# A change to a kernel

A Trainium2 kernel in raw Bass. Each change is traced through the code before it is run; then its result is given, and at the end why.

## The inputs

From the reference program:

~~~python
kernel_name = 'mk_metaformer_d2_conv_nchw128_r2_4f5443'
~~~

The reference program's inputs, by name, type and shape:

~~~text
x: float32 [16, 64, 36, 100]
L0_conv_w_d: float32 [64, 64, 1, 9]
L0_conv_w_u: float32 [64, 64, 1, 9]
L0_conv_w_r: float32 [64, 64, 9, 1]
L0_conv_w_l: float32 [64, 64, 9, 1]
L0_ffn_gate_w: float32 [32, 64]
L0_ffn_gate_b: float32 [32]
L0_ffn_weight1: float32 [32, 65, 256]
L0_ffn_weight2: float32 [32, 257, 64]
L1_conv_w_d: float32 [64, 64, 1, 9]
L1_conv_w_u: float32 [64, 64, 1, 9]
L1_conv_w_r: float32 [64, 64, 9, 1]
L1_conv_w_l: float32 [64, 64, 9, 1]
L1_ffn_W: float32 [64, 64]
L1_ffn_V: float32 [64, 64]
L1_ffn_gamma: float32 [64]
L1_ffn_beta: float32 [64]
~~~

## The kernel

This version passes the check below. Parts that the changes do not touch are left out, as marked.

~~~python
import concourse.bass as bass
from concourse import mybir
from contextlib import ExitStack
B, C, H, W = 16, 64, 36, 100
HB = B // 2
S = H * W
HP, WP = H // 2, W // 2
SLOT = S // 2
HALF = (HB + 1) * SLOT
KT = 9
OFFS = (0, -2, -1, 1, 2)
NO = len(OFFS)
CH_ROWS = 4
CH = CH_ROWS * W
NCH = H // CH_ROWS
RING = 3
E, D1, HID, D2, TOPK = 32, C + 1, 256, 257, 8
NG = 4
TC = 120
NTC = S // TC
SEG = 30
BODY = 4
EPS_C, EPS_T, EPS_BN = 1e-6, 1e-5, 1e-5
def metaformer(nc, x, conv_w, gate_w, gate_b, weight1, weight2, rnn_w, rnn_v, gamma, beta, out, t_dram, x1_dram, x2_dram):
    fp32 = mybir.dt.float32
    ALU = mybir.AluOpType
    ACT = mybir.ActivationFunctionType
    ds = bass.ds
    with ExitStack() as ctx:
        def sb(name, shape):
            return ctx.enter_context(nc.sbuf_tensor(name, shape, fp32))
        def sem(name):
            return ctx.enter_context(nc.semaphore(name))
        img = sb("img", [128, 2 * HALF])
        xl = sb("xl", [128, 2 * S])
        ring = sb("ring", [128, RING * CH])
        sq = sb("sq", [128, 2 * CH])
        rstd = sb("rstd", [128, 2 * CH])
        taps = sb("taps", [128, 4 * NO * 128])
        tt = sb("tt", [TC, 2 * 384])
        pooled = sb("pooled", [D1, B * E])
        ident = sb("ident", [128, 128])
        centre = sb("centre", [128, 128])
        average = sb("average", [128, 128])
        gate = sb("gate", [128, 2 * 128])
        gbias = sb("gbias", [128, 1])
        top8 = sb("top8", [128, TOPK])
        stat = sb("stat", [128, 8])
        lhg = sb("lhg", [128, 2 * 128])
        graw = sb("graw", [E, C])
        vt = sb("vt", [64, 64])
        wraw_r = sb("wraw_r", [64, 128])
        wbd = sb("wbd", [128, 128])
        gb = sb("gb", [64, 2])
        bns = sb("bns", [128, NG * 2 * NCH * 6])
        bnm = sb("bnm", [128, 16])
        brow = sb("brow", [1, 64])
        fold = sb("fold", [128, 128])
        warm = sb("warm", [1, 1])
        eps = sb("eps", [128, 5])
        ones = sb("ones", [1, SEG * B])
        PS = [ctx.enter_context(nc.psum_tensor(f"ps{i}", [128, 512], fp32)) for i in range(8)]
        def half(buf, h):
            return buf[h * 64:(h + 1) * 64]
        wraw = xl[:, 0:2 * C * KT]
        wt = xl[0:64, 2 * C * KT:2 * C * KT + 2 * KT * 128].rearrange("p (a k s o) -> p a k s o", a=2, k=KT, s=2)
        lh = xl[:, S:S + 2 * NG * 128]
        hidden = xl[:, S + 1024:S + 2048]
        outt = xl[0:64, S + 2048:S + 2560]
        yb = xl[0:64, 0:BODY * SEG * B].rearrange("p (s b t) -> p s b t", s=BODY, b=B)
        x2b = xl[0:64, 1920:3840].rearrange("p (b t) -> p b t", b=B)
        ob = xl[0:64, 3840:5760].rearrange("p (b t) -> p b t", b=B)
        wsc = [xl[:, 5760 + h * 64:5824 + h * 64] for h in range(2)]
        wrow = xl[0:64, 5888:5952]
        slots = img[:, :].rearrange("p (z b t) -> p z b t", z=2, b=HB + 1)
        def w1_at(e):
            z, b = [(0, 1), (0, 3), (0, 5), (0, 7), (0, 8)][e // 7]
            return slots[0:D1, z, b, (e % 7) * HID:(e % 7 + 1) * HID]
        def w2_at(c, e):
            return slots[:, 1, 1 + 2 * (2 * c + e // 16), (e % 16) * C:(e % 16 + 1) * C]
        def b2_at(e, n=1):
            if e < 16:
                return slots[0:1, 1, 8, e * C:(e + n) * C]
            return xl[0:1, S + 2560 + (e - 16) * C:S + 2560 + (e - 16 + n) * C]
        setup_dma, consts, gate_t, gate_ready = sem("setup_dma"), sem("consts"), sem("gate_t"), sem("gate_ready")
        centre_ready = sem("centre_ready")
        wdma, wtr, wcp, taps_ready = ([sem(f"{n}{l}") for l in range(2)] for n in ("wdma", "wtr", "wcp", "taps_ready"))
        class Norm:
            def __init__(self, n):
                self.loaded = [sem(f"{n}_loaded{r}") for r in range(RING)]
                self.stored = [sem(f"{n}_stored{r}") for r in range(RING)]
                self.copied = sem(f"{n}_copied")
                self.summed = sem(f"{n}_summed")
                self.centred = sem(f"{n}_centred")
                self.squared = sem(f"{n}_squared")
                self.var = sem(f"{n}_var")
                self.std = sem(f"{n}_std")
                self.rstd = sem(f"{n}_rstd")
                self.normed = sem(f"{n}_normed")
                self.mixed = sem(f"{n}_mixed")
                self.taken = sem(f"{n}_taken")
        ln = [Norm(f"ln{i}") for i in range(4)]
# ... lines 103 to 107 left out
        prob_saved = sem("prob_saved")
        transposed, pool_mm, pool_read = sem("transposed"), sem("pool_mm"), sem("pool_read")
        tt_ready = [sem(f"tt_ready{j}") for j in range(2)]
        ew_dma, hid_mm, hid_act, eo_mm, outt_ready, lh_zero, lh_tr, lh_ready, lhg_ready = (
            sem(n) for n in ("ew_dma", "hid_mm", "hid_act", "eo_mm", "outt_ready", "lh_zero", "lh_tr", "lh_ready", "lhg_ready"))
        rdma, rnn_t, rnn_w_ready, bn_pe, bn_dve, bn_step, rnn_ready = (
            sem(n) for n in ("rdma", "rnn_t", "rnn_w_ready", "bn_pe", "bn_dve", "bn_step", "rnn_ready"))
# ... lines 115 to 117 left out
        step_mm, step_y, seg_done, x2_in, added, out_st = (
            sem(n) for n in ("step_mm", "step_y", "seg_done", "x2_in", "added", "out_st"))
        STEPS = [H - 1, H - 2, W - 1, W - 2]
        LINES0 = [1, H, 2 * H - 1, 2 * H + W - 2]
        STEPS0 = [0, H - 1, 2 * H - 3, 2 * H + W - 4]
        LINES = 2 * H + 2 * W - 4
        assert LINES == LINES0[3] + STEPS[3]
        def nat(t):
            v = t if len(t.shape) == 3 else t.rearrange("b c h w -> b c (h w)")
            return [v[h * HB:(h + 1) * HB].rearrange("b c t -> c b t") for h in range(2)]
        def nat_all(t):
            return t.rearrange("b c t -> c b t")
        def rows_view(p, h):
            return img[p[0]:p[1], h * HALF:(h + 1) * HALF].rearrange("p (b r j) -> p b r j", r=H, j=WP)
        def cols_view(p, h):
            return img[p[0]:p[1], h * HALF:(h + 1) * HALF].rearrange("p (b r j) -> p b r j", r=W, j=HP)
        LOW, HIGH, ALL = (0, 64), (64, 128), (0, 128)
        SIDE = (LOW, HIGH)
# ... lines 136 to 141 left out
        SRC = [nat(x), nat(x), nat(t_dram), nat(x1_dram)]
        DST = [None, nat(t_dram), nat(x1_dram), nat(x2_dram)]
        EPS = [EPS_C, EPS_T, EPS_C, EPS_T]
        N2 = 2 * NCH
        PER = N2 // RING
        def unit(i, g, v):
            return 2 * g + v if i != 2 else g * -2 + (HB - 1 - v)
        def token_pieces(k):
            a, b = k * CH, (k + 1) * CH
            if b <= SLOT:
                return [(0, 0, a, CH)]
            if a >= SLOT:
                return [(0, 1, a - SLOT, CH)]
            return [(0, 0, a, SLOT - a), (SLOT - a, 1, 0, b - SLOT)]
        def slot_tokens(z, b, a, m):
            return slots[:, z, ds(b, 1), a:a + m].rearrange("p b t -> p (b t)")
        def whole(b):
            return slots[:, :, ds(b, 1), :].rearrange("p z b t -> p z (b t)")
        spare = slots[:, :, HB, :]
        def own(eng):
            eng.sem_inc(passed, 1)
        NIT = S // (BODY * SEG)
        HIT = NIT // 2
# ... lines 165 to 196 left out
        def sp_taps(sp, l):
            for q in range(4):
                sp.dma_start(half(wraw, q % 2)[:, (q // 2) * C * KT:(q // 2 + 1) * C * KT],
                             conv_w[4 * l + q].rearrange("o i a b -> o (i a b)")).then_inc(wdma[l], 16)
        @block.sync
        def _(sp):
            sp.dma_start(graw[:, :], gate_w).then_inc(setup_dma, 16)
            for q in range(4):
                sp.dma_start(gbias[q * E:(q + 1) * E, :], gate_b.rearrange("(e a) -> e a", a=1)).then_inc(setup_dma, 16)
            sp_taps(sp, 0)
            sp.dma_start(wraw_r[:, 0:64], rnn_w).then_inc(rdma, 16)
            sp.dma_start(wraw_r[:, 64:128], rnn_v).then_inc(rdma, 16)
            sp.dma_start(gb[:, 0:1], gamma.rearrange("(e a) -> e a", a=1)).then_inc(rdma, 16)
            sp.dma_start(gb[:, 1:2], beta.rearrange("(e a) -> e a", a=1)).then_inc(rdma, 16)
            sp_norm(sp, 0)
            sp_norm(sp, 1)
            sp.wait_ge(pool_read, NG)
            sp.wait_ge(prob_saved, NG)
            for e0 in range(0, E, 7):
                n = min(7, E - e0)
                z, b = [(0, 1), (0, 3), (0, 5), (0, 7), (0, 8)][e0 // 7]
                sp.dma_start(slots[0:D1, z, b, 0:n * HID].rearrange("p (e h) -> p e h", e=n),
                             weight1[e0:e0 + n].rearrange("e d h -> d e h")).then_inc(ew_dma, 16)
            for c in range(2):
                for e0 in (0, 16):
                    sp.dma_start(slots[:, 1, 1 + 2 * (2 * c + e0 // 16), 0:16 * C].rearrange("p (e o) -> p e o", e=16),
                                 weight2[e0:e0 + 16, c * 128:(c + 1) * 128, :].rearrange("e p o -> p e o")).then_inc(ew_dma, 16)
            for e0 in (0, 16):
                sp.dma_start(b2_at(e0, 16).rearrange("p (e o) -> p e o", e=16),
                             weight2[e0:e0 + 16, HID:D2, :].rearrange("e p o -> p e o")).then_inc(ew_dma, 16)
            sp_taps(sp, 1)
            sp_norm(sp, 2)
            sp_norm(sp, 3)
            sp.wait_ge(rnn_ready, 1)
            with sp.Fori(0, NIT) as i:
                sp.dma_start(x2b, nat_all(x2_dram)[:, :, ds(i * (BODY * SEG), BODY * SEG)]).then_inc(x2_in, 16)
                sp.wait_ge(added, i * BODY + 2 * BODY)
                sp.dma_start(nat_all(out.rearrange("b c h w -> b c (h w)"))[:, :, ds(i * (BODY * SEG), BODY * SEG)],
                             ob).then_inc(out_st, 16)
            sp.wait_ge(out_st, 16 * (NIT + 1))
        @block.gpsimd
        def _(pool):
            done = [0]
            def alone(ins):
                done[0] += 1
                ins.then_inc(pool_done, 1)
                pool.wait_ge(pool_done, done[0])
            for buf, value in ((ident, 0.0), (average, 0.0), (fold, 0.0), (gate, 0.0), (wbd, 0.0), (taps, 0.0), (ones, 1.0),
                               (pooled, 1.0)):
                alone(pool.memset(buf[:, :], value))
            for n, value in enumerate(EPS + [EPS_BN]):
                alone(pool.memset(eps[:, n:n + 1], value))
            for h in range(2):
                alone(pool.memset(half(average, h)[:, h * 64:(h + 1) * 64], 1.0 / C))
            for base in (0, 64, -64):
                alone(pool.affine_select(out=fold[:, :], in_=fold[:, :], compare_op=ALU.not_equal, fill=0.5, base=base,
                                         pattern=[[-1, 128]], channel_multiplier=1))
            pool.affine_select(out=ident[:, :], in_=ident[:, :], compare_op=ALU.not_equal, fill=1.0, base=0,
                               pattern=[[-1, 128]], channel_multiplier=1).then_inc(consts, 1)
            with pool.Fori(0, NG) as g:
                pool.wait_ge(prob_ready, g + 1)
                own(pool)
                pool.tensor_copy(whole(2 * g), spare).then_inc(prob_saved, 1)
            pool.wait_ge(pool_read, NG)
            pool.wait_ge(prob_saved, NG)
            pool.memset(lh, 0.0).then_inc(lh_zero, 1)
            pool.wait_ge(lh_ready, 1)
            pool.tensor_copy(lhg[:, :], lh[:, (NG - 1) * 256:NG * 256]).then_inc(lhg_ready, 1)
            with pool.Fori(0, NG - 1) as g:
                pool.wait_ge(ln[2].summed, g * N2 + N2)
                own(pool)
                pool.tensor_copy(lhg[:, :], lh[:, ds(g * -256 + (NG - 2) * 256, 256)]).then_inc(lhg_ready, 1)
        def pe_taps(pe, l):
            pe.wait_ge(wdma[l], 64)
            wk = wraw.rearrange("p (a i k) -> p a k i", a=2, k=KT)
            for a in range(2):
                for k in range(KT):
                    if a == 1 and k % 4 == 0:
                        pe.wait_ge(wcp[l], k // 4 + 1)
                    last = pe.transpose(PS[4 + k // 4][0:64, (k % 4) * 128:(k % 4 + 1) * 128], wk[:, a, k, :], ident[:, :])
                    if k % 4 == 3 or k == KT - 1:
                        last.then_inc(wtr[l], 1)
        def pe_norm(pe, i, before=None, after=None, ending=None):
            st = ln[i]
            with pe.Fori(0, NG) as g:
                for n in range(N2 + 2):
                    if n < N2:
                        r = n % RING
                        if before:
                            before(g, n)
                        if i == 0:
                            pe.wait_ge(st.loaded[r], 32 * (g * PER + (n // RING + 1)))
                        else:
                            pe.wait_ge(st.summed, g * N2 + (n + 1))
                        if n >= RING:
                            pe.wait_ge(st.normed, g * N2 + (n - RING + 1))
                        pe.matmul(PS[r][:, 0:CH], centre[:, :], ring[:, r * CH:(r + 1) * CH], start=True, stop=True
                                  ).then_inc(st.centred, 1)
                    if 1 <= n <= N2:
                        m = n - 1
                        pe.wait_ge(st.squared, g * N2 + (m + 1))
                        if m >= 2:
                            pe.wait_ge(st.std, g * N2 + (m - 1))
                        pe.matmul(PS[3 + m % 2][:, 0:CH], average[:, :], sq[:, (m % 2) * CH:(m % 2 + 1) * CH],
                                  start=True, stop=True).then_inc(st.var, 1)
                    if n >= 2 and after:
                        after(g, n - 2)
                pe.wait_ge(st.normed, g * N2 + N2)
                if ending:
                    ending(g)
                own(pe)
# ... lines 308 to 332 left out
        def pooling(pe, g):
            pe.wait_ge(prob_ready, g + 1)
            for c in range(NTC + 1):
# ... lines 336 to 344 left out
                if c >= 1:
# ... lines 346 to 351 left out
                    last.then_inc(pool_mm, 1)
            pe.wait_ge(pool_read, g + 1)
        def mixture(pe, g, n):
            v, k = n // NCH, n % NCH
# ... lines 356 to 363 left out
        def rnn_input(pe, g, n):
            v, k = n // NCH, n % NCH
            if n >= 2:
                pe.wait_ge(ln[3].taken, g * N2 + (n - 1))
            pe.wait_ge(ln[3].normed, g * N2 + (n + 1))
            for o, z, a, m in token_pieces(k):
                last = pe.matmul(PS[5 + n % 2][:, o:o + m], wbd[:, :], slot_tokens(z, 2 * g + v, a, m), start=True, stop=True)
            last.then_inc(ln[3].mixed, 1)
        def fill_bias(pe, bank, c0, w, first):
            pe.matmul(PS[bank][0:64, c0:c0 + w], brow[:, :], ones[:, c0:c0 + w], start=first, stop=False,
                      skip_group_check=True)
        def fill_input(pe, bank, h, z, t0, c0, w, last):
            acc = PS[bank][0:64, 0:SEG * B].rearrange("p (t b) -> p b t", b=B)
            tok = slots[:, ds(z, 1), 0:HB, ds(t0 + c0, w)].rearrange("p z b t -> p (z b) t")
            pe.matmul(acc[:, h * HB:(h + 1) * HB, c0:c0 + w], wsc[h], tok, start=False, stop=last, skip_group_check=True)
        @block.tensor
        def _(pe):
            pe.wait_ge(consts, 1)
# ... lines 382 to 388 left out
            pe_taps(pe, 0)
            pe.wait_ge(wcp[0], 6)
            pe.wait_ge(centre_ready, 1)
            pe_norm(pe, 0)
            pe.wait_ge(taps_ready[0], 1)
            for k in range(4):
                pe_sweep(pe, 0, k)
# ... lines 396 to 420 left out
            pe_norm(pe, 2, before=lambda g, n: mixture(pe, g, n))
            pe.wait_ge(taps_ready[1], 1)
            for k in range(4):
                pe_sweep(pe, 1, k)
            pe.wait_ge(rnn_w_ready, 1)
            pe_norm(pe, 3, after=lambda g, n: rnn_input(pe, g, n))
            pe.wait_ge(bn_dve, 1)
            pe.matmul(PS[7][:, 0:1], fold[:, :], bnm[:, 0:1], start=True, stop=True).then_inc(bn_pe, 1)
            pe.wait_ge(bn_dve, 2)
            pe.matmul(PS[7][:, 2:3], fold[:, :], bnm[:, 3:4], start=True, stop=True).then_inc(bn_pe, 1)
            pe.wait_ge(bn_dve, 3)
            pe.transpose(PS[7][0:64, 64:128], wrow, ident[0:64, 0:64])
            pe.transpose(PS[7][0:1, 128:192], bnm[0:64, 8:9], ident[0:64, 0:64]).then_inc(bn_pe, 1)
            pe.wait_ge(rnn_ready, 1)
            with pe.Fori(0, 2) as z:
                with pe.Fori(0, HIT) as j:
                    t0 = j * (BODY * SEG)
                    fill_bias(pe, 0, 0, SEG * B, True)
                    for h in range(2):
                        fill_input(pe, 0, h, z, t0, 0, SEG, h == 1)
                    for s in range(BODY):
                        for t in range(SEG):
                            n = s * SEG + t
                            if n == 0:
                                pe.wait_ge(step_y, BODY * SEG)
                                pe.sem_clear(step_y)
                            else:
                                pe.wait_ge(step_y, n)
                            if t == 0:
                                pe.sem_inc(seg_done, 1)
                            prev = yb[:, s, :, t - 1] if t else yb[:, (s - 1) % BODY, :, SEG - 1]
                            pe.matmul(PS[s % 2][0:64, t * B:(t + 1) * B], vt[:, :], prev, start=False, stop=True,
                                      skip_group_check=True).then_inc(step_mm, 1)
                            if s < BODY - 1 and t < 15:
                                if t < 5:
                                    fill_bias(pe, (s + 1) % 2, t * 96, 96, t == 0)
                                else:
                                    h, c = (t - 5) // 5, (t - 5) % 5
                                    fill_input(pe, (s + 1) % 2, h, z, t0 + (s + 1) * SEG, c * 6, 6, t == 14)
            pe.wait_ge(step_y, BODY * SEG)
            pe.sem_inc(seg_done, 1)
        def act_relayout(act, l):
            relayout(act, l, 1, lambda o, a: act.activation(o, a, ACT.Copy))
        def relayout(eng, l, h, move):
            eng.wait_ge(state[l][h], LINES0[2] - 1)
            eng.sem_inc(relaid[l][h], 1)
            with eng.Fori(0, HB) as b:
# ... lines 468 to 474 left out
                last.then_inc(relaid[l][h], 1)
            eng.wait_ge(relaid[l][h], HB + 1)
            eng.sem_inc(state[l][h], 1)
        def act_norm(act, i, copy=False, later=None, ending=None):
            st = ln[i]
            with act.Fori(0, NG) as g:
                def natural(v, piece):
                    h, hp = piece // 2, piece % 2
                    dst = half(xl, h)[:, v * S:(v + 1) * S].rearrange("p (r w) -> p r w", w=W)[:, hp::2, :]
                    src = cols_view(SIDE[hp], h)[:, ds(unit(i, g, v), 1), :, :].rearrange("p b w j -> p j (b w)")
                    ins = act.activation(dst, src, ACT.Copy)
                    if piece == 3:
                        ins.then_inc(st.copied, 1)
                if copy:
                    for piece in range(4):
                        natural(0, piece)
                for n in range(N2 + 1):
                    if n < N2:
                        act.wait_ge(st.centred, g * N2 + (n + 1))
                        if n >= 2:
                            act.wait_ge(st.var, g * N2 + (n - 1))
                        act.activation(sq[:, (n % 2) * CH:(n % 2 + 1) * CH], PS[n % RING][:, 0:CH], ACT.Square
                                       ).then_inc(st.squared, 1)
                    if n >= 1:
                        m = n - 1
                        act.wait_ge(st.var, g * N2 + (m + 1))
                        if m >= 2:
                            act.wait_ge(st.normed, g * N2 + (m - 1))
                        act.activation(rstd[:, (m % 2) * CH:(m % 2 + 1) * CH], PS[3 + m % 2][:, 0:CH], ACT.Sqrt,
                                       bias=eps[:, i:i + 1]).then_inc(st.std, 1)
                    if copy and n in (1, 3, 5, 7):
                        natural(1, n // 2)
                    if later and n < N2:
                        later(g, n)
                if ending:
                    ending(g)
        def take_logits(act, g, k):
            act.wait_ge(ln[1].mixed, g * NCH + (k + 1))
            for o, z, a, m in token_pieces(k):
                last = act.activation(spare[:, z, a:a + m], PS[5 + k % 2][:, o:o + m], ACT.Identity, bias=gbias[:, 0:1])
            last.then_inc(ln[1].taken, 1)
        def route(act, g):
            for k in range(NCH - 2, NCH):
                take_logits(act, g, k)
            act.wait_ge(top_found, g + 1)
            own(act)
            act.activation(whole(2 * g), spare, ACT.Exp, bias=stat[:, 0:1], accum_out=stat[:, 1:2]).then_inc(exp_done, 1)
            act.wait_ge(replaced, g + 1)
            act.activation(spare, spare, ACT.Exp, bias=stat[:, 0:1]).then_inc(exp0_done, 1)
            for c in range(1, NTC, 2):
                take_transposed(act, g, c, lambda o, a: act.activation(o, a, ACT.Copy))
            act.wait_ge(pool_mm, g * NTC + NTC)
            for v in range(2):
                for h in range(2):
                    last = act.activation(pooled[0:C, ds(g * 128 + (2 * v + h) * E, E)],
                                          half(PS[v], h)[:, h * E:(h + 1) * E], ACT.Copy)
            last.then_inc(pool_read, 1)
            act.wait_ge(prob_saved, g + 1)
            own(act)
        def take_transposed(eng, g, c, move):
            eng.wait_ge(transposed, g * NTC + (c + 1))
            if c >= 2:
                eng.wait_ge(pool_mm, g * NTC + (c - 1))
            move(tt[:, (c % 2) * 384:(c % 2 + 1) * 384], PS[5 + c % 2][0:TC, 0:384]).then_inc(tt_ready[c % 2], 1)
        @block.scalar
        def _(act):
            act.wait_ge(setup_dma, 80)
            act.wait_ge(consts, 1)
            act_norm(act, 0)
            act_relayout(act, 0)
            for h in range(2):
                act.wait_ge(state[0][h], LINES)
            act_norm(act, 1, copy=True,
                     later=lambda g, n: take_logits(act, g, n - NCH - 2) if n >= NCH + 2 else None,
                     ending=lambda g: route(act, g))
            for j in range(2):
                act.wait_ge(hid_mm, j + 1)
                act.activation(hidden[:, j * 512:(j + 1) * 512], PS[j][:, :], ACT.Gelu).then_inc(hid_act, 1)
            act_norm(act, 2)
            act_relayout(act, 1)
            for h in range(2):
                act.wait_ge(state[1][h], LINES)
            act_norm(act, 3, copy=True)
            act.wait_ge(bn_pe, 2)
            act.activation(bnm[0:64, 4:5], PS[7][0:64, 2:3], ACT.Sqrt, bias=eps[0:64, 4:5]).then_inc(bn_std, 1)
            act.wait_ge(rnn_ready, 1)
            act.activation(warm[:, :], ones[0:1, 0:1], ACT.Sigmoid)
            with act.Fori(0, NIT) as i:
                for s in range(BODY):
                    act.wait_ge(added, i * BODY + (s + 1))
                    for t in range(SEG):
                        n = s * SEG + t
                        act.wait_ge(step_mm, n + 1)
                        if n == BODY * SEG - 1:
                            act.sem_clear(step_mm)
                        act.activation(yb[:, s, :, t], PS[s % 2][0:64, t * B:(t + 1) * B], ACT.Sigmoid).then_inc(step_y, 1)
        def dve_taps(dve, l):
            for a in range(2):
                for j, (k0, k1) in enumerate(((0, 4), (4, 8), (8, 9))):
                    dve.wait_ge(wtr[l], a * 3 + j + 1)
                    dve.tensor_copy(wt[:, a, k0:k1, :, :],
                                    PS[4 + j][0:64, 0:(k1 - k0) * 128].rearrange("p (k s o) -> p k s o", s=2, o=64)
                                    ).then_inc(wcp[l], 1)
            dve.wait_ge(wcp[l], 6)
            for q in range(4):
                for ip in range(2):
                    for op in range(2):
                        d0, d1 = (-2, 2) if ip == op else (-1, 2) if ip < op else (-2, 1)
                        k0 = 2 * d0 + 4 + ip - op
                        dst = half(taps, ip)[:, q * NO * 128:(q + 1) * NO * 128].rearrange("p (d o c) -> p d o c", d=NO, o=2)
                        last = dve.tensor_copy(dst[:, d0 + 2:d1 + 3, op, :], wt[:, q // 2, k0:k0 + 2 * (d1 - d0) + 1:2, q % 2, :])
            last.then_inc(taps_ready[l], 1)
        def dve_norm(dve, i, later=None, ending=None):
            st = ln[i]
            with dve.Fori(0, NG) as g:
                units = [dve.snap(unit(i, g, v) + 1) for v in range(2)]
                for n in range(N2 + 2):
                    if n < N2 and i > 0:
                        v, k, r = n // NCH, n % NCH, n % RING
                        rc = ring[:, r * CH:(r + 1) * CH]
                        dve.wait_ge(st.loaded[r], 32 * (g * PER + (n // RING + 1)))
                        if i == 2:
                            dve.wait_ge(st.mixed, g * N2 + (n + 1))
                            add = PS[5 + n % 2][:, 0:CH]
                        else:
                            dve.wait_ge(st.copied, g * 2 + (v + 1))
                            add = xl[:, v * S + k * CH:v * S + (k + 1) * CH]
                        dve.tensor_tensor(rc, add, rc, ALU.add).then_inc(st.summed, 1)
                    if 1 <= n <= N2:
                        m = n - 1
                        v, k, r = m // NCH, m % NCH, m % RING
                        dve.wait_ge(st.std, g * N2 + (m + 1))
                        rs = rstd[:, (m % 2) * CH:(m % 2 + 1) * CH]
                        dve.reciprocal(rs, rs).then_inc(st.rstd, 1)
                        dve.wait_ge(st.rstd, g * N2 + (m + 1))
                        if i in (0, 2):
                            for h in range(2):
                                for wp in range(2):
                                    dst = rows_view(SIDE[wp], h)[:, ds(units[v], 1), k * CH_ROWS:(k + 1) * CH_ROWS, :]
                                    pick = (lambda t: half(t, h).rearrange("p (r j e) -> p r j e", j=WP, e=2)[:, :, :, wp])
                                    last = dve.tensor_tensor(dst.rearrange("p b r j -> p (b r) j"), pick(PS[r][:, 0:CH]), pick(rs),
                                                             ALU.mult)
                        elif i == 1:
                            last = dve.tensor_tensor(xl[:, v * S + k * CH:v * S + (k + 1) * CH], PS[r][:, 0:CH], rs, ALU.mult)
                        else:
                            for o, z, a, c in token_pieces(k):
                                last = dve.tensor_tensor(slot_tokens(z, 2 * g + v, a, c), PS[r][:, o:o + c], rs[:, o:o + c], ALU.mult)
                        last.then_inc(st.normed, 1)
                    if n >= 2 and later:
                        later(g, n - 2)
                if ending:
                    ending(g)
        def dve_route(dve, g):
            dve.wait_ge(ln[1].taken, g * NCH + NCH)
            own(dve)
            dve.max(top8[:, :], spare).then_inc(top_max, 1)
            dve.wait_ge(top_max, g + 1)
            dve.tensor_scalar(stat[:, 0:1], top8[:, 0:1], -1.0, None, ALU.mult).then_inc(top_found, 1)
            dve.wait_ge(exp_done, g + 1)
            own(dve)
# ... lines 635 to 638 left out
            dve.wait_ge(prob_diff, g + 1)
            dve.tensor_scalar(spare, spare, stat[:, 2:3], None, ALU.mult).then_inc(prob_ready, 1)
            for c in range(0, NTC, 2):
                take_transposed(dve, g, c, lambda o, a: dve.tensor_copy(o, a))
# ... lines 643 to 652 left out
        def dve_layer(dve, l):
            dve.wait_ge(ln[2 * l].normed, NG * N2)
            for h in range(2):
                dve.sem_inc(state[l][h], 1)
            dve_sweep(dve, l, 0)
            dve_sweep(dve, l, 1)
            relayout(dve, l, 0, lambda o, a: dve.tensor_copy(o, a))
            dve_sweep(dve, l, 2)
            dve_sweep(dve, l, 3)
        def bn_take(dve, g, n):
            dve.wait_ge(ln[3].mixed, g * N2 + (n + 1))
            dve.bn_stats(bns[:, ds(g * (N2 * 6) + n * 6, 6)], PS[5 + n % 2][:, 0:CH]).then_inc(ln[3].taken, 1)
        @block.vector
        def _(dve):
            dve.wait_ge(consts, 1)
            dve.tensor_tensor(centre[:, :], ident[:, :], average[:, :], ALU.subtract).then_inc(centre_ready, 1)
            dve.wait_ge(gate_t, 1)
            for v in range(2):
# ... lines 671 to 674 left out
            dve.wait_ge(rnn_t, 1)
            for h in range(2):
                dve.tensor_copy(half(wbd, h)[:, h * 64:(h + 1) * 64], PS[7][0:64, 64:128])
            dve.tensor_copy(vt[:, :], PS[7][0:64, 128:192]).then_inc(rnn_w_ready, 1)
            dve_taps(dve, 0)
            dve_norm(dve, 0)
            dve_layer(dve, 0)
            dve_norm(dve, 1, ending=lambda g: dve_route(dve, g))
            dve.wait_ge(eo_mm, 1)
            dve.tensor_copy(outt, PS[2][0:64, :]).then_inc(outt_ready, 1)
            dve.wait_ge(lh_zero, 1)
# ... lines 686 to 695 left out
            dve_norm(dve, 3, later=lambda g, n: bn_take(dve, g, n))
            def link(ins, n):
                ins.then_inc(bn_step, 1)
                dve.wait_ge(bn_step, n)
            dve.wait_ge(ln[3].taken, NG * N2)
            dve.bn_aggr(bnm[:, 0:2], bns[:, :]).then_inc(bn_dve, 1)
            dve.wait_ge(bn_pe, 1)
            link(dve.tensor_tensor(bnm[:, 2:3], bnm[:, 0:1], PS[7][:, 0:1], ALU.subtract), 1)
            dve.scalar_tensor_tensor(out=bnm[:, 3:4], in0=bnm[:, 2:3], scalar=bnm[:, 2:3], in1=bnm[:, 1:2],
                                     op0=ALU.mult, op1=ALU.add).then_inc(bn_dve, 1)
            dve.wait_ge(bn_std, 1)
            link(dve.reciprocal(bnm[0:64, 5:6], bnm[0:64, 4:5]), 2)
            link(dve.tensor_tensor(bnm[0:64, 6:7], bnm[0:64, 5:6], gb[:, 0:1], ALU.mult), 3)
            link(dve.tensor_tensor(bnm[0:64, 7:8], PS[7][0:64, 0:1], bnm[0:64, 6:7], ALU.mult), 4)
            link(dve.tensor_tensor(bnm[0:64, 8:9], gb[:, 1:2], bnm[0:64, 7:8], ALU.subtract), 5)
            dve.tensor_scalar(wrow, wraw_r[:, 0:64], bnm[0:64, 6:7], None, ALU.mult).then_inc(bn_dve, 1)
            for h in range(2):
                link(dve.memset(wsc[h], 0.0), 6 + h)
            dve.memset(yb[:, BODY - 1, :, SEG - 1], 0.0).then_inc(step_y, BODY * SEG)
            dve.wait_ge(bn_pe, 3)
            for h in range(2):
                dve.tensor_copy(half(wsc[h], h), PS[7][0:64, 64:128])
            dve.tensor_copy(brow[:, :], PS[7][0:1, 128:192]).then_inc(rnn_ready, 1)
            dve.sem_inc(added, BODY)
            dve.sem_inc(out_st, 16)
            with dve.Fori(0, NIT) as i:
                dve.wait_ge(x2_in, i * 16 + 16)
                dve.wait_ge(out_st, i * 16 + 16)
                for s in range(BODY):
                    dve.wait_ge(seg_done, i * BODY + (s + 2))
                    dve.tensor_tensor(ob[:, :, s * SEG:(s + 1) * SEG], x2b[:, :, s * SEG:(s + 1) * SEG], yb[:, s, :, :],
                                      ALU.add).then_inc(added, 1)
_INS = ['x', 'L0_conv_w_d', 'L0_conv_w_u', 'L0_conv_w_r', 'L0_conv_w_l', 'L0_ffn_gate_w', 'L0_ffn_gate_b', 'L0_ffn_weight1',
        'L0_ffn_weight2', 'L1_conv_w_d', 'L1_conv_w_u', 'L1_conv_w_r', 'L1_conv_w_l', 'L1_ffn_W', 'L1_ffn_V', 'L1_ffn_gamma',
        'L1_ffn_beta']
_OUTS = [((B, C, H, W), 'float32')]
def kernel(**inputs):
# ... lines 733 to 738 left out
    for name in _INS:
        v = _np.ascontiguousarray(inputs[name])
        arrays[f"in_{name}_dram"] = v
        a[name] = nc.dram_tensor(f"in_{name}_dram", v.shape, _mybir.dt.from_np(v.dtype), kind="ExternalInput").ap()
    outs = [nc.dram_tensor(f"out_{i}_dram", shape, _mybir.dt.from_np(_np.dtype(dtype)), kind="ExternalOutput").ap()
            for i, (shape, dtype) in enumerate(_OUTS)]
    scratch = [nc.dram_tensor(f"{n}_dram", (B, C, S), _mybir.dt.float32, kind="Internal").ap() for n in ("t", "x1", "x2")]
# ... lines 746 to 751 left out
~~~

## The check

Each version is built for the chip and then run in the instruction-level simulator with its race detector on. The run must end, and the outputs must be finite and agree with the reference within bounds. A version can fail by a data race, a semaphore race, a deadlock, NaN or inf, wrong values, a read of memory that it has not written, or a refusal by the build. The simulator fills memory that was never written with NaN and refuses most reads of bytes that still belong to an earlier tile.

## Change 1, to the kernel above

~~~diff
--- before.py
+++ after.py
@@ -35,44 +35,45 @@
         xl = sb("xl", [128, 2 * S])
         ring = sb("ring", [128, RING * CH])
         sq = sb("sq", [128, 2 * CH])
-        rstd = sb("rstd", [128, 2 * CH])
+        rstd = sb("rstd", [128, CH])
+        pick = sb("pick", [128, 254])
+        spread = sb("spread", [128, 5 * 128])
         taps = sb("taps", [128, 4 * NO * 128])
         tt = sb("tt", [TC, 2 * 384])
         pooled = sb("pooled", [D1, B * E])
         ident = sb("ident", [128, 128])
         centre = sb("centre", [128, 128])
-        average = sb("average", [128, 128])
+        average = sq[:, 0:128]
         gate = sb("gate", [128, 2 * 128])
         gbias = sb("gbias", [128, 1])
         top8 = sb("top8", [128, TOPK])
         stat = sb("stat", [128, 8])
         lhg = sb("lhg", [128, 2 * 128])
         graw = sb("graw", [E, C])
-        vt = sb("vt", [64, 64])
+        vt = sb("vt", [65, 64])
         wraw_r = sb("wraw_r", [64, 128])
         wbd = sb("wbd", [128, 128])
         gb = sb("gb", [64, 2])
         bns = sb("bns", [128, NG * 2 * NCH * 6])
         bnm = sb("bnm", [128, 16])
-        brow = sb("brow", [1, 64])
         fold = sb("fold", [128, 128])
         warm = sb("warm", [1, 1])
         eps = sb("eps", [128, 5])
-        ones = sb("ones", [1, SEG * B])
+        ones = sb("ones", [1, B])
         PS = [ctx.enter_context(nc.psum_tensor(f"ps{i}", [128, 512], fp32)) for i in range(8)]
         def half(buf, h):
             return buf[h * 64:(h + 1) * 64]
         wraw = xl[:, 0:2 * C * KT]
         wt = xl[0:64, 2 * C * KT:2 * C * KT + 2 * KT * 128].rearrange("p (a k s o) -> p a k s o", a=2, k=KT, s=2)
-        lh = xl[:, S:S + 2 * NG * 128]
         hidden = xl[:, S + 1024:S + 2048]
         outt = xl[0:64, S + 2048:S + 2560]
-        yb = xl[0:64, 0:BODY * SEG * B].rearrange("p (s b t) -> p s b t", s=BODY, b=B)
+        yb = xl[0:65, 0:BODY * SEG * B].rearrange("p (s b t) -> p s b t", s=BODY, b=B)
         x2b = xl[0:64, 1920:3840].rearrange("p (b t) -> p b t", b=B)
         ob = xl[0:64, 3840:5760].rearrange("p (b t) -> p b t", b=B)
         wsc = [xl[:, 5760 + h * 64:5824 + h * 64] for h in range(2)]
         wrow = xl[0:64, 5888:5952]
         slots = img[:, :].rearrange("p (z b t) -> p z b t", z=2, b=HB + 1)
+        lh = slots[:, 0, 1, 0:2 * NG * 128]
         def w1_at(e):
             z, b = [(0, 1), (0, 3), (0, 5), (0, 7), (0, 8)][e // 7]
             return slots[0:D1, z, b, (e % 7) * HID:(e % 7 + 1) * HID]
@@ -83,7 +84,7 @@
                 return slots[0:1, 1, 8, e * C:(e + n) * C]
             return xl[0:1, S + 2560 + (e - 16) * C:S + 2560 + (e - 16 + n) * C]
         setup_dma, consts, gate_t, gate_ready = sem("setup_dma"), sem("consts"), sem("gate_t"), sem("gate_ready")
-        centre_ready = sem("centre_ready")
+        centre_ready, pick_ready, spread_ready = sem("centre_ready"), sem("pick_ready"), sem("spread_ready")
         wdma, wtr, wcp, taps_ready = ([sem(f"{n}{l}") for l in range(2)] for n in ("wdma", "wtr", "wcp", "taps_ready"))
         class Norm:
             def __init__(self, n):
@@ -94,8 +95,10 @@
                 self.centred = sem(f"{n}_centred")
                 self.squared = sem(f"{n}_squared")
                 self.var = sem(f"{n}_var")
+                self.kept = sem(f"{n}_kept")
                 self.std = sem(f"{n}_std")
                 self.rstd = sem(f"{n}_rstd")
+                self.spread = sem(f"{n}_spread")
                 self.normed = sem(f"{n}_normed")
                 self.mixed = sem(f"{n}_mixed")
                 self.taken = sem(f"{n}_taken")
@@ -146,6 +149,8 @@
         PER = N2 // RING
         def unit(i, g, v):
             return 2 * g + v if i != 2 else g * -2 + (HB - 1 - v)
+        def stat_rows(n):
+            return n % 4, 2 * (n // 4)
         def token_pieces(k):
             a, b = k * CH, (k + 1) * CH
             if b <= SLOT:
@@ -253,12 +258,23 @@
                                          pattern=[[-1, 128]], channel_multiplier=1))
             pool.affine_select(out=ident[:, :], in_=ident[:, :], compare_op=ALU.not_equal, fill=1.0, base=0,
                                pattern=[[-1, 128]], channel_multiplier=1).then_inc(consts, 1)
+            alone(pool.memset(pick[:, :], 0.0))
+            for h in range(2):
+                alone(pool.memset(half(pick, h)[:, 126 + h:127 + h], 1.0 / C))
+            alone(pool.memset(spread[:, :], 0.0))
+            pool.sem_inc(pick_ready, 1)
+            for n in range(N2 + 2):
+                for h in range(2):
+                    q, p = stat_rows(n)
+                    part = spread[:, p * 64 + h * 64:p * 64 + (h + 1) * 64]
+                    alone(pool.affine_select(out=part, in_=part, compare_op=ALU.not_equal, fill=1.0, base=-(32 * q + p + h),
+                                             pattern=[[0, 64]], channel_multiplier=1))
+            pool.sem_inc(spread_ready, 1)
             with pool.Fori(0, NG) as g:
                 pool.wait_ge(prob_ready, g + 1)
                 own(pool)
                 pool.tensor_copy(whole(2 * g), spare).then_inc(prob_saved, 1)
-            pool.wait_ge(pool_read, NG)
-            pool.wait_ge(prob_saved, NG)
+            pool.wait_ge(eo_mm, 1)
             pool.memset(lh, 0.0).then_inc(lh_zero, 1)
             pool.wait_ge(lh_ready, 1)
             pool.tensor_copy(lhg[:, :], lh[:, (NG - 1) * 256:NG * 256]).then_inc(lhg_ready, 1)
@@ -289,16 +305,24 @@
                         else:
                             pe.wait_ge(st.summed, g * N2 + (n + 1))
                         if n >= RING:
-                            pe.wait_ge(st.normed, g * N2 + (n - RING + 1))
+                            pe.wait_ge(st.kept, g * N2 + (n - RING + 1))
                         pe.matmul(PS[r][:, 0:CH], centre[:, :], ring[:, r * CH:(r + 1) * CH], start=True, stop=True
                                   ).then_inc(st.centred, 1)
-                    if 1 <= n <= N2:
-                        m = n - 1
+                    if n >= 2:
+                        m = n - 2
+                        q, p = stat_rows(m)
+                        c0 = 126 - 32 * q - p
                         pe.wait_ge(st.squared, g * N2 + (m + 1))
-                        if m >= 2:
-                            pe.wait_ge(st.std, g * N2 + (m - 1))
-                        pe.matmul(PS[3 + m % 2][:, 0:CH], average[:, :], sq[:, (m % 2) * CH:(m % 2 + 1) * CH],
-                                  start=True, stop=True).then_inc(st.var, 1)
+                        pe.matmul(PS[3][:, 0:CH], pick[:, c0:c0 + 128], sq[:, (m % 2) * CH:(m % 2 + 1) * CH],
+                                  start=(m == 0), stop=(m == N2 - 1)).then_inc(st.var, 1)
+                pe.wait_ge(st.rstd, g + 1)
+                for n in range(N2 + 2):
+                    if n < N2:
+                        q, p = stat_rows(n)
+                        if n >= RING:
+                            pe.wait_ge(st.normed, g * N2 + (n - RING + 1))
+                        pe.matmul(PS[n % RING][:, 0:CH], spread[32 * q:32 * q + 32, p * 64:p * 64 + 128],
+                                  rstd[32 * q:32 * q + 32, :], start=True, stop=True).then_inc(st.spread, 1)
                     if n >= 2 and after:
                         after(g, n - 2)
                 pe.wait_ge(st.normed, g * N2 + N2)
@@ -369,13 +393,10 @@
             for o, z, a, m in token_pieces(k):
                 last = pe.matmul(PS[5 + n % 2][:, o:o + m], wbd[:, :], slot_tokens(z, 2 * g + v, a, m), start=True, stop=True)
             last.then_inc(ln[3].mixed, 1)
-        def fill_bias(pe, bank, c0, w, first):
-            pe.matmul(PS[bank][0:64, c0:c0 + w], brow[:, :], ones[:, c0:c0 + w], start=first, stop=False,
-                      skip_group_check=True)
-        def fill_input(pe, bank, h, z, t0, c0, w, last):
+        def fill_input(pe, bank, h, z, t0, c0, w, first):
             acc = PS[bank][0:64, 0:SEG * B].rearrange("p (t b) -> p b t", b=B)
             tok = slots[:, ds(z, 1), 0:HB, ds(t0 + c0, w)].rearrange("p z b t -> p (z b) t")
-            pe.matmul(acc[:, h * HB:(h + 1) * HB, c0:c0 + w], wsc[h], tok, start=False, stop=last, skip_group_check=True)
+            pe.matmul(acc[:, h * HB:(h + 1) * HB, c0:c0 + w], wsc[h], tok, start=first, stop=True, skip_group_check=True)
         @block.tensor
         def _(pe):
             pe.wait_ge(consts, 1)
@@ -389,6 +410,8 @@
             pe_taps(pe, 0)
             pe.wait_ge(wcp[0], 6)
             pe.wait_ge(centre_ready, 1)
+            pe.wait_ge(pick_ready, 1)
+            pe.wait_ge(spread_ready, 1)
             pe_norm(pe, 0)
             pe.wait_ge(taps_ready[0], 1)
             for k in range(4):
@@ -435,9 +458,8 @@
             with pe.Fori(0, 2) as z:
                 with pe.Fori(0, HIT) as j:
                     t0 = j * (BODY * SEG)
-                    fill_bias(pe, 0, 0, SEG * B, True)
                     for h in range(2):
-                        fill_input(pe, 0, h, z, t0, 0, SEG, h == 1)
+                        fill_input(pe, 0, h, z, t0, 0, SEG, h == 0)
                     for s in range(BODY):
                         for t in range(SEG):
                             n = s * SEG + t
@@ -449,14 +471,12 @@
                             if t == 0:
                                 pe.sem_inc(seg_done, 1)
                             prev = yb[:, s, :, t - 1] if t else yb[:, (s - 1) % BODY, :, SEG - 1]
-                            pe.matmul(PS[s % 2][0:64, t * B:(t + 1) * B], vt[:, :], prev, start=False, stop=True,
-                                      skip_group_check=True).then_inc(step_mm, 1)
-                            if s < BODY - 1 and t < 15:
-                                if t < 5:
-                                    fill_bias(pe, (s + 1) % 2, t * 96, 96, t == 0)
-                                else:
-                                    h, c = (t - 5) // 5, (t - 5) % 5
-                                    fill_input(pe, (s + 1) % 2, h, z, t0 + (s + 1) * SEG, c * 6, 6, t == 14)
+                            for c in range(2):
+                                last = pe.matmul(PS[s % 2][c * 32:(c + 1) * 32, t * B:(t + 1) * B], vt[:, c * 32:(c + 1) * 32],
+                                                 prev, start=False, stop=True, skip_group_check=True)
+                            last.then_inc(step_mm, 1)
+                            if s < BODY - 1 and t < 20:
+                                fill_input(pe, (s + 1) % 2, t // 10, z, t0 + (s + 1) * SEG, (t % 10) * 3, 3, t == 0)
             pe.wait_ge(step_y, BODY * SEG)
             pe.sem_inc(seg_done, 1)
         def act_relayout(act, l):
@@ -475,7 +495,7 @@
                 last.then_inc(relaid[l][h], 1)
             eng.wait_ge(relaid[l][h], HB + 1)
             eng.sem_inc(state[l][h], 1)
-        def act_norm(act, i, copy=False, later=None, ending=None):
+        def act_norm(act, i, copy=False, ending=None):
             st = ln[i]
             with act.Fori(0, NG) as g:
                 def natural(v, piece):
@@ -488,33 +508,28 @@
                 if copy:
                     for piece in range(4):
                         natural(0, piece)
-                for n in range(N2 + 1):
-                    if n < N2:
-                        act.wait_ge(st.centred, g * N2 + (n + 1))
-                        if n >= 2:
-                            act.wait_ge(st.var, g * N2 + (n - 1))
-                        act.activation(sq[:, (n % 2) * CH:(n % 2 + 1) * CH], PS[n % RING][:, 0:CH], ACT.Square
-                                       ).then_inc(st.squared, 1)
-                    if n >= 1:
-                        m = n - 1
-                        act.wait_ge(st.var, g * N2 + (m + 1))
-                        if m >= 2:
-                            act.wait_ge(st.normed, g * N2 + (m - 1))
-                        act.activation(rstd[:, (m % 2) * CH:(m % 2 + 1) * CH], PS[3 + m % 2][:, 0:CH], ACT.Sqrt,
-                                       bias=eps[:, i:i + 1]).then_inc(st.std, 1)
+                for n in range(N2):
+                    act.wait_ge(st.kept, g * N2 + (n + 1))
+                    if n >= 2:
+                        act.wait_ge(st.var, g * N2 + (n - 1))
+                    act.activation(sq[:, (n % 2) * CH:(n % 2 + 1) * CH], xl[:, n * CH:(n + 1) * CH], ACT.Square
+                                   ).then_inc(st.squared, 1)
                     if copy and n in (1, 3, 5, 7):
                         natural(1, n // 2)
-                    if later and n < N2:
-                        later(g, n)
+                act.wait_ge(st.var, g * N2 + N2)
+                act.activation(rstd[:, :], PS[3][:, 0:CH], ACT.Sqrt, bias=eps[:, i:i + 1]).then_inc(st.std, 1)
                 if ending:
                     ending(g)
+                elif copy:
+                    act.wait_ge(st.normed, g * N2 + N2)
+                    own(act)
         def take_logits(act, g, k):
             act.wait_ge(ln[1].mixed, g * NCH + (k + 1))
             for o, z, a, m in token_pieces(k):
                 last = act.activation(spare[:, z, a:a + m], PS[5 + k % 2][:, o:o + m], ACT.Identity, bias=gbias[:, 0:1])
             last.then_inc(ln[1].taken, 1)
         def route(act, g):
-            for k in range(NCH - 2, NCH):
+            for k in range(NCH):
                 take_logits(act, g, k)
             act.wait_ge(top_found, g + 1)
             own(act)
@@ -544,9 +559,7 @@
             act_relayout(act, 0)
             for h in range(2):
                 act.wait_ge(state[0][h], LINES)
-            act_norm(act, 1, copy=True,
-                     later=lambda g, n: take_logits(act, g, n - NCH - 2) if n >= NCH + 2 else None,
-                     ending=lambda g: route(act, g))
+            act_norm(act, 1, copy=True, ending=lambda g: route(act, g))
             for j in range(2):
                 act.wait_ge(hid_mm, j + 1)
                 act.activation(hidden[:, j * 512:(j + 1) * 512], PS[j][:, :], ACT.Gelu).then_inc(hid_act, 1)
@@ -567,7 +580,7 @@
                         act.wait_ge(step_mm, n + 1)
                         if n == BODY * SEG - 1:
                             act.sem_clear(step_mm)
-                        act.activation(yb[:, s, :, t], PS[s % 2][0:64, t * B:(t + 1) * B], ACT.Sigmoid).then_inc(step_y, 1)
+                        act.activation(yb[0:64, s, :, t], PS[s % 2][0:64, t * B:(t + 1) * B], ACT.Sigmoid).then_inc(step_y, 1)
         def dve_taps(dve, l):
             for a in range(2):
                 for j, (k0, k1) in enumerate(((0, 4), (4, 8), (8, 9))):
@@ -584,11 +597,12 @@
                         dst = half(taps, ip)[:, q * NO * 128:(q + 1) * NO * 128].rearrange("p (d o c) -> p d o c", d=NO, o=2)
                         last = dve.tensor_copy(dst[:, d0 + 2:d1 + 3, op, :], wt[:, q // 2, k0:k0 + 2 * (d1 - d0) + 1:2, q % 2, :])
             last.then_inc(taps_ready[l], 1)
+            dve.wait_ge(taps_ready[l], 1)
         def dve_norm(dve, i, later=None, ending=None):
             st = ln[i]
             with dve.Fori(0, NG) as g:
                 units = [dve.snap(unit(i, g, v) + 1) for v in range(2)]
-                for n in range(N2 + 2):
+                for n in range(N2 + 1):
                     if n < N2 and i > 0:
                         v, k, r = n // NCH, n % NCH, n % RING
                         rc = ring[:, r * CH:(r + 1) * CH]
@@ -600,25 +614,28 @@
                             dve.wait_ge(st.copied, g * 2 + (v + 1))
                             add = xl[:, v * S + k * CH:v * S + (k + 1) * CH]
                         dve.tensor_tensor(rc, add, rc, ALU.add).then_inc(st.summed, 1)
-                    if 1 <= n <= N2:
+                    if n >= 1:
                         m = n - 1
-                        v, k, r = m // NCH, m % NCH, m % RING
-                        dve.wait_ge(st.std, g * N2 + (m + 1))
-                        rs = rstd[:, (m % 2) * CH:(m % 2 + 1) * CH]
-                        dve.reciprocal(rs, rs).then_inc(st.rstd, 1)
-                        dve.wait_ge(st.rstd, g * N2 + (m + 1))
+                        dve.wait_ge(st.centred, g * N2 + (m + 1))
+                        dve.tensor_copy(xl[:, m * CH:(m + 1) * CH], PS[m % RING][:, 0:CH]).then_inc(st.kept, 1)
+                dve.wait_ge(st.std, g + 1)
+                dve.reciprocal(rstd[:, :], rstd[:, :]).then_inc(st.rstd, 1)
+                for n in range(N2 + 2):
+                    if n < N2:
+                        v, k = n // NCH, n % NCH
+                        xc, rs = xl[:, n * CH:(n + 1) * CH], PS[n % RING][:, 0:CH]
+                        dve.wait_ge(st.spread, g * N2 + (n + 1))
                         if i in (0, 2):
                             for h in range(2):
                                 for wp in range(2):
                                     dst = rows_view(SIDE[wp], h)[:, ds(units[v], 1), k * CH_ROWS:(k + 1) * CH_ROWS, :]
-                                    pick = (lambda t: half(t, h).rearrange("p (r j e) -> p r j e", j=WP, e=2)[:, :, :, wp])
-                                    last = dve.tensor_tensor(dst.rearrange("p b r j -> p (b r) j"), pick(PS[r][:, 0:CH]), pick(rs),
-                                                             ALU.mult)
+                                    parity = (lambda t: half(t, h).rearrange("p (r j e) -> p r j e", j=WP, e=2)[:, :, :, wp])
+                                    last = dve.tensor_tensor(dst.rearrange("p b r j -> p (b r) j"), parity(xc), parity(rs), ALU.mult)
                         elif i == 1:
-                            last = dve.tensor_tensor(xl[:, v * S + k * CH:v * S + (k + 1) * CH], PS[r][:, 0:CH], rs, ALU.mult)
+                            last = dve.tensor_tensor(xc, xc, rs, ALU.mult)
                         else:
                             for o, z, a, c in token_pieces(k):
-                                last = dve.tensor_tensor(slot_tokens(z, 2 * g + v, a, c), PS[r][:, o:o + c], rs[:, o:o + c], ALU.mult)
+                                last = dve.tensor_tensor(slot_tokens(z, 2 * g + v, a, c), xc[:, o:o + c], rs[:, o:o + c], ALU.mult)
                         last.then_inc(st.normed, 1)
                     if n >= 2 and later:
                         later(g, n - 2)
@@ -675,7 +692,7 @@
             dve.wait_ge(rnn_t, 1)
             for h in range(2):
                 dve.tensor_copy(half(wbd, h)[:, h * 64:(h + 1) * 64], PS[7][0:64, 64:128])
-            dve.tensor_copy(vt[:, :], PS[7][0:64, 128:192]).then_inc(rnn_w_ready, 1)
+            dve.tensor_copy(vt[0:64, :], PS[7][0:64, 128:192]).then_inc(rnn_w_ready, 1)
             dve_taps(dve, 0)
             dve_norm(dve, 0)
             dve_layer(dve, 0)
@@ -711,11 +728,12 @@
             dve.tensor_scalar(wrow, wraw_r[:, 0:64], bnm[0:64, 6:7], None, ALU.mult).then_inc(bn_dve, 1)
             for h in range(2):
                 link(dve.memset(wsc[h], 0.0), 6 + h)
-            dve.memset(yb[:, BODY - 1, :, SEG - 1], 0.0).then_inc(step_y, BODY * SEG)
+            link(dve.memset(yb[64:65], 1.0), 8)
+            dve.memset(yb[0:64, BODY - 1, :, SEG - 1], 0.0).then_inc(step_y, BODY * SEG)
             dve.wait_ge(bn_pe, 3)
             for h in range(2):
                 dve.tensor_copy(half(wsc[h], h), PS[7][0:64, 64:128])
-            dve.tensor_copy(brow[:, :], PS[7][0:1, 128:192]).then_inc(rnn_ready, 1)
+            dve.tensor_copy(vt[64:65, :], PS[7][0:1, 128:192]).then_inc(rnn_ready, 1)
             dve.sem_inc(added, BODY)
             dve.sem_inc(out_st, 16)
             with dve.Fori(0, NIT) as i:
@@ -723,7 +741,7 @@
                 dve.wait_ge(out_st, i * 16 + 16)
                 for s in range(BODY):
                     dve.wait_ge(seg_done, i * BODY + (s + 2))
-                    dve.tensor_tensor(ob[:, :, s * SEG:(s + 1) * SEG], x2b[:, :, s * SEG:(s + 1) * SEG], yb[:, s, :, :],
+                    dve.tensor_tensor(ob[:, :, s * SEG:(s + 1) * SEG], x2b[:, :, s * SEG:(s + 1) * SEG], yb[0:64, s, :, :],
                                       ALU.add).then_inc(added, 1)
 _INS = ['x', 'L0_conv_w_d', 'L0_conv_w_u', 'L0_conv_w_r', 'L0_conv_w_l', 'L0_ffn_gate_w', 'L0_ffn_gate_b', 'L0_ffn_weight1',
         'L0_ffn_weight2', 'L1_conv_w_d', 'L1_conv_w_u', 'L1_conv_w_r', 'L1_conv_w_l', 'L1_ffn_W', 'L1_ffn_V', 'L1_ffn_gamma',
~~~

### Trace

1. Hunks in order.
- Buffers: `rstd` becomes [128, 400]. `pick` [128, 254] and `spread` [128, 640] are new. `average` aliases `sq[:, 0:128]`, `vt` gets 65 rows, `brow` goes, `ones` shrinks to [1, 16], `yb` covers 65 partitions, and `lh` moves to `slots[:, 0, 1, 0:1024]`.
- Semaphores: `pick_ready`, `spread_ready`, and per norm `kept` and `spread`. `stat_rows` is new.
- Pool: builds `pick` and `spread`; the `lh` memset waits on `eo_mm`.
- `pe_norm`: centring on PS[0..2], variance accumulated in PS[3], then a spread loop on PS[0..2].
- RNN on PE: the bias fill goes, fills run at t < 20, and each step is two 32-column matmuls.
- `act_norm`, `route`: squares read `xl`, one Sqrt per g, all logits taken in `route`.
- DVE: wait after the taps, `dve_norm` in two loops, `vt` halves written separately, `yb[64:65]` set to 1, `yb[0:64]` in the final add.

2. Space. Removed per partition: 400 + 128 + 64 + 464 = 1056 words. Added: 254 + 640 = 894. The total shrinks by 648 bytes.

3. Is `average` overwritten before use? Pool writes it before `consts`. DVE reads it for `centre` and increments `centre_ready`. PE waits on that before the first `centred`, and ACT first writes `sq` after `kept`, which follows `centred`. The alias is closed by `pe.wait_ge(centre_ready, 1)`.

4. Indices of `pick`. `c0 = 126 - 32q - p`; columns 126 and 127 land at output rows 32q+p and 32q+p+1.
- n=0: c0=126, slice 126:254, rows 0 and 1.
- n=7: q=3, p=2, c0=28, rows 98 and 99.
- n=17: q=1, p=8, c0=86, rows 40 and 41.

All are in range and distinct. `start=(m == 0)` clears the bits once; later matmuls add zeros elsewhere. Unused rows hold 0, so Sqrt with eps and the reciprocal stay finite.

5. Indices of `spread`. For n=17 the slice is rows 32:64, columns 512:640, exactly the width. The fill puts 1.0 at partition 32q+p+h over columns (p+h)*64 onwards, so output partitions 0-63 get row 32q+p and 64-127 get the next. The trips n=18, 19 fill q=2, 3 with p=8, still inside. Row starts 0, 32, 64 and 96 are the legal tile rows in the Trainium skill's TensorE page. Could different row tiles write one bank at once? Neighbours use different banks of three; n and n+3 share one, but `pe.wait_ge(st.normed, ... n - RING + 1)` requires DVE to have consumed the earlier result.

6. `pe_norm` against ACT and DVE, g=0. PE n=0..2 write PS[0..2]; n=3 waits `kept` 1. DVE trip n=1 copies PS[0] to `xl[:, 0:400]` and makes `kept` 1. ACT squares after `kept` 1; PE at n=2 waits `squared` 1 and makes `var` 1. ACT n=2 waits `var` 1 before reusing `sq` half 0. At the end PE m=17 gives `var` 18, ACT makes `std` 1, DVE `rstd` 1, and PE starts spreading. `rstd` implies all `kept`, so PS[0..2] are free. Next g, PS[3] is restarted after `rstd`, which follows the Sqrt; PS[0] after `normed` 18. No cycle appears.

7. Norms 1 and 3, where `xl` holds the copied input too. DVE adds from `xl` chunk n at trip n and overwrites that chunk at trip n+1, after `centred`, which depends on the add. DVE trip 9 waits `copied` 2; ACT issues piece 3 at n=7 after `kept` 8 and `var` 6. DVE reaches `kept` 8 at trip 8 and PE reaches `var` 6 at n=7, both before needing chunk 9. Does ACT overwrite `xl` for g+1 while it is in use? Norm 3 closes it with the new `act.wait_ge(st.normed, g * N2 + N2)`. Norm 1 ends in `route`, whose `pool_mm` wait for the full count follows the probabilities derived from all logits.

8. Deferred logits. PE's logits may need `ln[1].taken`; ACT enters `route` after Sqrt and takes k=0..8 while PE spreads. ACT needs only `mixed` there, and PE's normalised input comes from DVE, which in norm 1 has no `later` callback. `spare` is slot 8, while the natural copies read units 0..7. The previous g is guarded by `prob_saved`. The body of `logits` is left out.

9. New overwrites of `xl` in norms 0 and 2. `wraw` and `wt` live there. PE transposes are done by `wcp`, and the final reads of `wt` finish at `dve.wait_ge(taps_ready[l], 1)`. For norm 2, `hidden` and the biases are consumed before `eo_mm`, and `outt` feeds `lh`. The calls between `lh_zero` and norm 3 are left out, and so is `sp_norm`.

10. Does `lh` collide in `slots`? It lies over w1 experts 0-6 at z=0, b=1. The hidden matmuls precede `hid_act`, then `eo_mm`, on which pool waits. In norm 2 DVE writes slots 8,7 / 6,5 / 4,3 / 2,1. Slot 1 is written only at g=3. Pool's last `lhg` copy reads `lh[0:256]` after `summed` 54. That `lhg` feeds the mixture of g=3, whose `mixed` precedes `summed`, `kept`, `std` and `normed`. The exact wait line inside `mixture` is left out. Probabilities sit in even slots: g=1 writes slot 6 after g=0 read it.

11. DVE operands. Each multiply has `xc` in SBUF and `rs` in PSUM, so one PSUM input and one SBUF tensor. The read of `xc` after DVE's own write is ordered through `kept`, `squared`, `var`, `std`. In norm 3, DVE trip n's `later` needs `mixed` n-1; PE's `after(n-2)` needs `normed` n-1, already given.

12. RNN. `yb[64:65]` is set and closed by `link(..., 8)`, the number after 6 and 7. `vt[64:65]` is written before `rnn_ready`. K=65 multiplies 64 states and the constant 1, adding the bias once per column. The outputs start at partitions 0 and 32, legal column tiles in separate quadrants; PE matmuls complete in issue order, so the increment on the second covers both.

13. Fills: t=0..9 cover h=0, c0=0,3..27; t=10..19 cover h=1. `start` at t=0 clears the bits of the 64 output partitions; later fills overwrite disjoint columns, and step matmuls accumulate. At s, t=0 `step_y` shows ACT finished s-1, the last user of bank (s+1)%2. Bank 0 is refilled at the next j after the s=3 waits, when s=2 is read. Values match the old bias plus input.

14. Nothing traced fails. The riskiest new access is the centred chunk kept in `xl`, overwritten by ACT's natural copies in the next g; it is closed by `act.wait_ge(st.normed, g * N2 + N2)` for norm 3 and by the `pool_mm` wait for norm 1. Remaining doubt lies in left-out users such as `sp_norm` and `mixture`. The forecast is a pass.

Verdict before the run: it passes the check (chance of passing: 80 in 100).

### Result

The version passed the check.

## Why change 1 passed

A near version failed with a data race:

~~~text
RaceCondition: Single-core race (core 0)
WRITE(xl) without proper synchronization with prior op READ(xl) which is DVE instruction #18, but this WRITE is only synchronized with DVE instructions through #14.
Prior Instruction I-5452 : DVE TensorCopy out=[dt.float32@taps_set+163904:[[2560, 64], [128, 5], [1, 64]]] in=[dt.float32@xl_set+1152:[[7200, 64], [256, 5], [1, 64]]] 
Current Instruction I-5483 : DVE TensorCopy wait:S[ln0_centred]>=R[DVE_tmp_5480] out=[dt.float32@xl_set+800:[[7200, 128], [1, 400]]] in=[dt.float32@ps2_set:[[512, 128], [1, 400]]]  update:S[ln0_kept]++1
~~~

From that version to this one:

~~~diff
--- before.py
+++ after.py
@@ -66,5 +66,4 @@
         wraw = xl[:, 0:2 * C * KT]
         wt = xl[0:64, 2 * C * KT:2 * C * KT + 2 * KT * 128].rearrange("p (a k s o) -> p a k s o", a=2, k=KT, s=2)
-        lh = xl[:, S:S + 2 * NG * 128]
         hidden = xl[:, S + 1024:S + 2048]
         outt = xl[0:64, S + 2048:S + 2560]
@@ -75,4 +74,5 @@
         wrow = xl[0:64, 5888:5952]
         slots = img[:, :].rearrange("p (z b t) -> p z b t", z=2, b=HB + 1)
+        lh = slots[:, 0, 1, 0:2 * NG * 128]
         def w1_at(e):
             z, b = [(0, 1), (0, 3), (0, 5), (0, 7), (0, 8)][e // 7]
@@ -275,6 +275,5 @@
                 own(pool)
                 pool.tensor_copy(whole(2 * g), spare).then_inc(prob_saved, 1)
-            pool.wait_ge(pool_read, NG)
-            pool.wait_ge(prob_saved, NG)
+            pool.wait_ge(eo_mm, 1)
             pool.memset(lh, 0.0).then_inc(lh_zero, 1)
             pool.wait_ge(lh_ready, 1)
@@ -599,4 +598,5 @@
                         last = dve.tensor_copy(dst[:, d0 + 2:d1 + 3, op, :], wt[:, q // 2, k0:k0 + 2 * (d1 - d0) + 1:2, q % 2, :])
             last.then_inc(taps_ready[l], 1)
+            dve.wait_ge(taps_ready[l], 1)
         def dve_norm(dve, i, later=None, ending=None):
             st = ln[i]
~~~

The new `dve_norm` keeps every centred chunk in `xl`: `dve.tensor_copy(xl[:, m * CH:(m + 1) * CH], PS[m % RING][:, 0:CH])`. In norm 0 that begins while `dve_taps` may still be reading `wt`, which starts at column 2·C·KT = 1152 of `xl`. PE starts norm 0 after `pe.wait_ge(wcp[0], 6)`, which shows that `wt` is written, not that it has been read into `taps`. So `centred` does not order the copy behind the 16 tap copies.

The added `dve.wait_ge(taps_ready[l], 1)` does: the last tap copy carries that increment.

The near version lacks the line. The other differing lines move `lh` out of columns 3600 to 4623 of `xl`, which the centred chunks of norm 2 would overwrite while pool still copies from it; they do not touch the pair in the message. The message names I-5452, which reads `xl_set+1152` into `taps`, and I-5483, which writes columns 800 to 1199 from `ps2_set`, the m=2 chunk. They share columns 1152 to 1199; the writer was synchronized with DVE only through #14, the reader is #18. The deciding rule comes from the message: for the race detector, a DVE overwrite like this one still needs a wait or an explicit drain covering the earlier DVE instruction's read. Whether this pair would go wrong on a chip was not run; the Trainium skill's Vector page measures stale reads after writes, not this direction.

In the earlier kernel `dve_norm(dve, 0)` wrote `img`, not `xl`. In the printed lines, DVE's first write to `xl` after `dve_taps` came in norm 1, behind the sweeps that PE starts after `pe.wait_ge(taps_ready[0], 1)`.

The trace in hindsight. The forecast was right. Step 9 decided it: it names the new overwrite of `wt` in `xl` and the `taps_ready` wait that closes it. It does not spell out that `wcp` alone leaves the tap reads open, and step 14 ranks ACT's natural copies as riskier.

Step 10 is false in "It lies over w1 experts 0-6": `lh` takes 1024 columns at 256 per expert, so experts 0 to 3. Its conclusion stands.

Steps 8, 9 and 10 rested partly on left-out lines of `logits`, `sp_norm` and `mixture`; the pass settles those doubts for the simulator only.

To carry over. When a change makes an engine write a buffer that its own earlier instructions read as scratch, check that a wait or an explicit drain covers completion of the last such read; a semaphore showing that the scratch was filled is not enough for the race detector.
